# A change to a kernel

A Trainium2 kernel in Tile for eight cores. Each change is traced through the code before it is run; then its result is given, and at the end why.

## The inputs

From the reference program:

~~~python
kernel_name = 'mk_xattn_ffn_d1_seqx_r8_9e6e47'
~~~

The reference program's inputs, by name, type and shape, before any split over the cores:

~~~text
x: bfloat16 [16, 128, 256]
fside_S2_0: bfloat16 [128]
ctx_2048: bfloat16 [16, 128, 256]
L0_xattn_k: bfloat16 [16, 256]
L0_ffn_Wg: bfloat16 [16, 256]
L0_ffn_W1: bfloat16 [16, 176, 256]
L0_ffn_W3: bfloat16 [16, 176, 256]
L0_ffn_W2: bfloat16 [16, 256, 176]
L0_ffn_Ws1: bfloat16 [352, 256]
L0_ffn_Ws3: bfloat16 [352, 256]
L0_ffn_Ws2: bfloat16 [256, 352]
~~~

## The kernel

This version passes the check below. Lines that stand in the diff are not repeated here, as marked.

~~~python
# ... lines 1 to 5 stand in the diff
    get_dma_mask_from_physical,
    logical_to_physical_core_id,
)
AX = ("core_a", "core_b", "hbm")
BF = mybir.dt.bfloat16
F32 = mybir.dt.float32
ALU = mybir.AluOpType
# ... lines 13 to 18 stand in the diff
        "ctx_2048": (None, AX, None),
        "fside_S2_0": (AX,),
        "L0_xattn_k": (AX, None),
    }
def kernel(tc, ins, outs):
    nc = tc.nc
# ... lines 25 to 114 stand in the diff
            fill=1.0, base=0, channel_multiplier=1,
        )
        G.memset(J[:], 0.0)
        G.affine_select(
# ... lines 119 to 357 stand in the diff
~~~

## The check

Each version is built for the chip and then run in the instruction-level simulator with its race detector on. The run must end, and the outputs must be finite and agree with the reference within bounds. A version can fail by a data race, a semaphore race, a deadlock, NaN or inf, wrong values, a read of memory that it has not written, or a refusal by the build. The simulator fills memory that was never written with NaN and refuses most reads of bytes that still belong to an earlier tile. Tile gives a tile its slot at its first write; tiles of one tag take their slots in the order in which the code first writes them, while other ready work may be reordered; a deadlock over slots is found when the kernel is built.

## Change 1, to the kernel above

~~~diff
--- before.py
+++ after.py
@@ -1,5 +1,4 @@
 import concourse.bass as bass
-import concourse.tile as tile
 from concourse import mybir
 from concourse.libnrt import (
     PhysicalAddress,
@@ -13,6 +12,7 @@
 ACTF = mybir.ActivationFunctionType
 X = mybir.AxisListType.X
 GROUPS = [list(range(8))]
+NK = 22
 def input_shard_spec():
     return {
         "x": (None, AX, None),
@@ -25,90 +25,84 @@
     out = outs[0]
     V, S, G, PE, SP = nc.vector, nc.scalar, nc.gpsimd, nc.tensor, nc.sync
     x, ctx = ins["x"], ins["ctx_2048"]
-    kpad = nc.dram_tensor("kpad", [2, 512], BF)
-    gath = nc.dram_tensor("gath", [16, 128, 256], BF)
+    kpad = nc.dram_tensor("kpad", [512], BF)
+    gath = [nc.dram_tensor(f"gath{o}", [16, 8, 8, 256], BF) for o in range(2)]
+    pid = SP.partition_id()
     with tc.sbuf_pool(name="w", bufs=1) as wp, tc.sbuf_pool(
         name="s", bufs=2
-    ) as sp, tc.psum_pool(name="ps", bufs=1) as pp:
+    ) as sp, tc.psum_pool(name="ps", bufs=1) as pp, tc.manual_schedule():
+        HH = [1, 0]
+        dum = wp.tile([128, 512], BF, name="dum")
+        V.memset(dum[:], 0.0)
         xt = wp.tile([128, 2, 256], BF, name="xt")
         ct = wp.tile([128, 2, 256], BF, name="ct")
         skip = wp.tile([128, 2], BF, name="skip")
         Hk = wp.tile([128, 2, 256], BF, name="Hk")
-        z = wp.tile([2, 128], BF, name="z")
-        V.memset(z[:], 0.0)
-        for hh in range(2):
-            SP.dma_start(
-                out=xt[:, hh, :],
-                in_=x[:, 8 * hh : 8 * hh + 8, :].rearrange("b j d -> j b d"),
-            )
-        S.dma_start(out=kpad[:, 128:384], in_=ins["L0_xattn_k"][:, :])
-        S.dma_start(out=kpad[:, 0:128], in_=z[:])
-        for hh in range(2):
-            SP.dma_start(
-                out=ct[:, hh, :],
-                in_=ctx[:, 8 * hh : 8 * hh + 8, :].rearrange("b j d -> j b d"),
-            )
-        fs = ins["fside_S2_0"][:]
-        with nc.allow_non_contiguous_dma(reason="256 skip values"):
-            for hh in range(2):
-                G.dma_start(
-                    out=skip[:, hh : hh + 1],
-                    in_=bass.AP(
-                        tensor=fs.tensor, offset=8 * hh, ap=[[1, 8], [0, 16], [1, 1]]
-                    ),
-                )
-        kp = kpad[:, :]
-        S.dma_start(
-            out=Hk[:],
-            in_=bass.AP(tensor=kp.tensor, offset=1, ap=[[1, 128], [512, 2], [1, 256]]),
-        )
-        NI = 2816
+        def tok(src, o):
+            h = HH[o]
+            return src[:, 8 * h : 8 * h + 8, :].rearrange("b j d -> j b d")
+        SP.dma_start(out=xt[:, 0, :], in_=tok(x, 0))
+        S.dma_start(out=ct[:, 0, :], in_=tok(ctx, 0))
+        SP.dma_start(out=xt[:, 1, :], in_=tok(x, 1))
+        S.dma_start(out=ct[:, 1, :], in_=tok(ctx, 1))
+        kin = ins["L0_xattn_k"][:, :]
+        SP.dma_start(
+            out=Hk[:, 0, :],
+            in_=bass.AP(tensor=kin.tensor, offset=129, ap=[[1, 128], [1, 256]]),
+        )
+        SP.dma_start(
+            out=kpad[:].rearrange("(r c) -> r c", r=2),
+            in_=bass.AP(tensor=kin.tensor, offset=0, ap=[[0, 2], [1, 256]]),
+        )
         WgT = wp.tile([128, 2, 16], BF, name="WgT")
         Ws1T = wp.tile([128, 2, 352], BF, name="Ws1T")
         Ws3T = wp.tile([128, 2, 352], BF, name="Ws3T")
-        W1T = [wp.tile([128, 2, 704], BF, name=f"W1T{q}") for q in range(4)]
-        W3T = [wp.tile([128, 2, 704], BF, name=f"W3T{q}") for q in range(4)]
-        W2n = wp.tile([128, 2, NI], BF, name="W2n")
-        W2T = wp.tile([128, 22, 2, 128], BF, name="W2T")
+        KP = [(0, 4), (4, 10), (10, 16), (16, 22)]
+        W1T = [wp.tile([128, b - a, 2, 128], BF, name=f"W1T{a}") for a, b in KP]
+        W3T = [wp.tile([128, b - a, 2, 128], BF, name=f"W3T{a}") for a, b in KP]
+        W2n = wp.tile([128, 16, 2, 8, NK], BF, name="W2n")
+        W2p = wp.tile([128, 2, NK, 16, 8], BF, name="W2p")
+        W2T = wp.tile([128, NK, 2, 128], BF, name="W2T")
         Ws2n = wp.tile([128, 2, 384], BF, name="Ws2n")
         Ws2T = wp.tile([128, 3, 2, 128], BF, name="Ws2T")
-        w1 = ins["L0_ffn_W1"].rearrange("e i d -> (e i) d")
-        w3 = ins["L0_ffn_W3"].rearrange("e i d -> (e i) d")
-        w2 = ins["L0_ffn_W2"]
-        SP.dma_start_transpose(out=WgT[:], in_=ins["L0_ffn_Wg"][:, :])
+        V.memset(Ws2n[:, :, 352:384], 0.0)
+        w1 = ins["L0_ffn_W1"].rearrange("e (s k) d -> (e s) (k d)", k=NK)
+        w3 = ins["L0_ffn_W3"].rearrange("e (s k) d -> (e s) (k d)", k=NK)
         SP.dma_start_transpose(out=Ws1T[:], in_=ins["L0_ffn_Ws1"][:, :])
         SP.dma_start_transpose(out=Ws3T[:], in_=ins["L0_ffn_Ws3"][:, :])
-        V.memset(Ws2n[:, :, 352:384], 0.0)
-        def ld13(q):
-            SP.dma_start_transpose(out=W1T[q][:], in_=w1[q * 704 : (q + 1) * 704, :])
-            SP.dma_start_transpose(out=W3T[q][:], in_=w3[q * 704 : (q + 1) * 704, :])
-        ld13(0)
         SP.dma_start(
-            out=W2n[:].rearrange("p t (e i) -> p t e i", e=16),
-            in_=w2.rearrange("e (p t) i -> p t e i", t=2),
+            out=Hk[:, 1, :],
+            in_=bass.AP(tensor=kpad[:].tensor, offset=129, ap=[[1, 128], [1, 256]]),
+        )
+        SP.dma_start_transpose(out=WgT[:], in_=ins["L0_ffn_Wg"][:, :])
+        SP.dma_start(
+            out=W2n[:].rearrange("p e t s k -> p e (t s k)"),
+            in_=ins["L0_ffn_W2"].rearrange("e (p t) i -> p e (t i)", t=2),
         )
         SP.dma_start(
             out=Ws2n[:, :, 0:352],
             in_=ins["L0_ffn_Ws2"].rearrange("(p t) i -> p t i", t=2),
         )
-        ld13(1)
+        def ld13(q):
+            a, b = KP[q]
+            for W, w in ((W1T, w1), (W3T, w3)):
+                SP.dma_start_transpose(
+                    out=W[q][:].rearrange("p k c f -> p (k c) f"),
+                    in_=w[:, a * 256 : b * 256],
+                )
+        for q in range(4):
+            ld13(q)
         for t in range(2):
             SP.dma_start_transpose(out=Ws2T[:, :, t, :], in_=Ws2n[:, t, :])
-        ld13(2)
-        for t in range(2):
-            SP.dma_start_transpose(out=W2T[:, 0:11, t, :], in_=W2n[:, t, 0 : 11 * 128])
-        ld13(3)
-        for t in range(2):
-            SP.dma_start_transpose(
-                out=W2T[:, 11:22, t, :], in_=W2n[:, t, 11 * 128 : 22 * 128]
-            )
         I = wp.tile([128, 128], BF, name="I")
         J = wp.tile([128, 128], BF, name="J")
         Mf = wp.tile([128, 16], F32, name="Mf")
-        M = wp.tile([128, 8, 16], BF, name="M")
-        Sel = wp.tile([16, NI], BF, name="Sel")
-        tie = wp.tile([128, 16], F32, name="tie")
+        M = wp.tile([128, 2, 8, 16], BF, name="M")
+        Sel = wp.tile([16, 16, 8], BF, name="Sel")
+        tie = wp.tile([128, 2, 16], F32, name="tie")
         gm8 = wp.tile([128, 2, 8], F32, name="gm8")
+        mhalf = wp.tile([128, 2], F32, name="mhalf")
+        ebase = wp.tile([128, 32], F32, name="ebase")
         G.memset(I[:], 0.0)
         G.affine_select(
             out=I[:], in_=I[:], pattern=[[-1, 128]], compare_op=ALU.not_equal,
@@ -119,239 +113,390 @@
             out=J[:], in_=J[:], pattern=[[1, 128]], compare_op=ALU.not_equal,
             fill=1.0, base=-127, channel_multiplier=1,
         )
+        G.memset(mhalf[:], -0.5)
+        fs = ins["fside_S2_0"][:]
+        with nc.allow_non_contiguous_dma(reason="256 skip values"):
+            for o in range(2):
+                G.dma_start(
+                    out=skip[:, o : o + 1],
+                    in_=bass.AP(
+                        tensor=fs.tensor, offset=8 * HH[o], ap=[[1, 8], [0, 16], [1, 1]]
+                    ),
+                )
+        V.memset(gm8[:], -1.0)
+        for _ in range(10):
+            dps = pp.tile([128, 512], F32, name="dps", tag="au", bufs=4)
+            PE.matmul(dps[:], lhsT=dum[:, 0:128], rhs=dum[:], start=True, stop=True)
+        T = wp.tile([128, 2, 256], BF, name="T")
+        cT = wp.tile([128, 2, 2, 128], BF, name="cT")
+        vT = wp.tile([128, 2, 2, 128], BF, name="vT")
+        v = wp.tile([128, 2, 256], BF, name="v")
+        w = wp.tile([128, 2, 256], BF, name="wsk")
+        ss = wp.tile([128, 2, 256], BF, name="ss")
+        u = wp.tile([128, 2, 256], BF, name="u")
+        kv = wp.tile([128, 2, 2, 8, 8, 16], BF, name="kv")
+        P = wp.tile([128, 2, 2, 8, 8, 16], BF, name="P")
+        xn = pp.tile([128, 2, 256], F32, name="xn", tag="xn")
+        xs = wp.tile([128, 2, 256], F32, name="xs")
+        hn = wp.tile([128, 2, 256], BF, name="hn")
+        xnT = wp.tile([128, 2, 2, 128], BF, name="xnT")
+        midb = pp.tile([128, 2, 256], F32, name="midb", tag="mid")
+        tpb = pp.tile([128, 4, 2, 128], BF, name="tpb", tag="tp")
+        turn = {"mid": 0, "tp": 0}
+        def mid():
+            turn["mid"] += 1
+            return midb[:, turn["mid"] % 2, :]
+        def tpt():
+            turn["tp"] += 1
+            return tpb[:, turn["tp"] % 4]
+        def hankel(o):
+            G.affine_select(
+                out=Hk[:, o, 0:128], in_=Hk[:, o, 0:128], pattern=[[1, 128]],
+                compare_op=ALU.is_ge, fill=0.0, base=-127, channel_multiplier=1,
+            )
+            Tp = mid()
+            PE.matmul(Tp, lhsT=J[:], rhs=Hk[:, o, :], start=True, stop=True)
+            S.copy(T[:, o, :], Tp)
+        def transp(dst, src, eng):
+            tp = tpt()
+            for c in range(2):
+                PE.transpose(tp[:, c, :], src[:, c * 128 : (c + 1) * 128], I[:])
+            if eng is S:
+                S.copy(dst, tp)
+            else:
+                eng.tensor_copy(dst, tp)
+        def norm(dst, src, mv, r):
+            V.tensor_scalar(dst, src, mv[:, 0:1], r, op0=ALU.subtract, op1=ALU.mult)
+        def mkkv(o, c):
+            V.tensor_tensor(
+                kv[:, o, c],
+                vT[:, o, c, :].rearrange("p (i b) -> p i b", b=16)
+                .unsqueeze(2).to_broadcast([128, 8, 8, 16]),
+                cT[:, o, c, :].rearrange("p (j b) -> p j b", b=16)
+                .unsqueeze(1).to_broadcast([128, 8, 8, 16]),
+                op=ALU.mult,
+            )
+        def conv(o, lc, ih):
+            y = pp.tile([128, 4, 8, 16], F32, name="y", tag="au", bufs=4)
+            isl = slice(4 * ih, 4 * ih + 4)
+            if lc == 0:
+                PE.matmul(y[:], lhsT=T[:, o, 0:128], rhs=kv[:, o, 0, isl],
+                          start=True, stop=True)
+            else:
+                PE.matmul(y[:], lhsT=T[:, o, 128:256], rhs=kv[:, o, 0, isl],
+                          start=True, stop=False)
+                PE.matmul(y[:], lhsT=T[:, o, 0:128], rhs=kv[:, o, 1, isl],
+                          start=False, stop=True)
+            return y
+        def evac(y):
+            yb = sp.tile([128, 4, 8, 16], BF, name="yb", bufs=3)
+            S.copy(yb[:], y[:])
+            return yb
+        def mulx(o, lc, ih, yb):
+            V.tensor_tensor(
+                P[:, o, lc, 4 * ih : 4 * ih + 4],
+                yb[:],
+                cT[:, o, lc, 64 * ih : 64 * ih + 64]
+                .rearrange("p (i b) -> p i b", b=16)
+                .unsqueeze(2).to_broadcast([128, 4, 8, 16]),
+                op=ALU.mult,
+            )
+        def xn0(o):
+            PE.matmul(xn[:, o, :], lhsT=I[:], rhs=xt[:, o, :], start=(o == 0), stop=False,
+                      skip_group_check=True)
+        def summ(o, lc, stop):
+            for i in range(8):
+                PE.matmul(
+                    xn[:, o, lc * 128 : (lc + 1) * 128],
+                    lhsT=P[:, o, lc, i].rearrange("p j b -> p (j b)"),
+                    rhs=I[:], start=False, stop=(stop and i == 7),
+                    skip_group_check=True,
+                )
+        def skipsum(o):
+            Sp = mid()
+            PE.matmul(Sp, lhsT=M[:, o].rearrange("p j b -> p (j b)"), rhs=w[:, o, :],
+                      start=True, stop=True)
+            S.copy(ss[:, o, :], Sp)
+            G.tensor_tensor(u[:, o, :], ss[:, o, :], ct[:, o, :], op=ALU.mult)
+        def addu(o):
+            PE.matmul(xn[:, o, :], lhsT=I[:], rhs=u[:, o, :], start=False, stop=False,
+                      skip_group_check=True)
+        def w2perm(t, a, b):
+            G.tensor_copy(
+                W2p[:, t, a:b],
+                W2n[:, :, t, :, a:b].rearrange("p e s k -> p k e s"),
+            )
+        st = wp.tile([128, 2, 6], F32, name="st")
+        mv = wp.tile([128, 2, 2], F32, name="mv")
+        ve = wp.tile([128, 2], F32, name="ve")
+        rr = wp.tile([128, 2], F32, name="rr")
+        for o in range(2):
+            V.bn_stats(st[:, o, :], xt[:, o, :])
+            V.bn_aggr(mv[:, o, :], st[:, o, :])
+            V.tensor_scalar(ve[:, o : o + 1], mv[:, o, 1:2], 1e-5, None, op0=ALU.add)
+            G.tensor_tensor(rr[:, o : o + 1], ve[:, o : o + 1], mhalf[:, 0:1], op=ALU.pow)
         V.tensor_reduce(
             out=Mf[:], in_=I[:].rearrange("p (j b) -> p b j", b=16), axis=X, op=ALU.add
         )
-        V.tensor_copy(M[:], Mf[:].unsqueeze(1).to_broadcast([128, 8, 16]))
+        for o in range(2):
+            norm(v[:, o, :], xt[:, o, :], mv[:, o, :], rr[:, o : o + 1])
+        hankel(0)
+        transp(cT[:, 0], ct[:, 0, :], S)
+        transp(vT[:, 0], v[:, 0, :], V)
+        transp(cT[:, 1], ct[:, 1, :], S)
+        transp(vT[:, 1], v[:, 1, :], S)
+        hankel(1)
+        for o in range(2):
+            G.tensor_tensor(
+                M[:, o], Mf[:].unsqueeze(1).to_broadcast([128, 8, 16]),
+                skip[:, o : o + 1].unsqueeze(2).to_broadcast([128, 8, 16]), op=ALU.mult,
+            )
+        for o in range(2):
+            G.tensor_tensor(w[:, o, :], v[:, o, :], ct[:, o, :], op=ALU.mult)
+        mkkv(0, 0)
+        mkkv(0, 1)
+        xn0(0)
+        xn0(1)
+        y00, y01 = conv(0, 0, 0), conv(0, 0, 1)
+        y10, y11 = conv(0, 1, 0), conv(0, 1, 1)
+        b00, b01 = evac(y00), evac(y01)
+        mulx(0, 0, 0, b00)
+        skipsum(0)
+        mkkv(1, 0)
+        b10 = evac(y10)
+        mulx(0, 0, 1, b01)
+        b11 = evac(y11)
+        z00, z01 = conv(1, 0, 0), conv(1, 0, 1)
+        summ(0, 0, False)
+        mulx(0, 1, 0, b10)
+        mulx(0, 1, 1, b11)
+        skipsum(1)
+        mkkv(1, 1)
+        c00, c01 = evac(z00), evac(z01)
+        addu(0)
+        summ(0, 1, True)
+        z10, z11 = conv(1, 1, 0), conv(1, 1, 1)
+        mulx(1, 0, 0, c00)
+        st2 = wp.tile([128, 2, 6], F32, name="st2")
+        mv2 = wp.tile([128, 2, 2], F32, name="mv2")
+        ve2 = wp.tile([128, 2], F32, name="ve2")
+        rr2 = wp.tile([128, 2], F32, name="rr2")
+        def ln2a(o):
+            V.bn_stats(st2[:, o, :], xn[:, o, :])
+            V.bn_aggr(mv2[:, o, :], st2[:, o, :])
+            V.tensor_scalar(ve2[:, o : o + 1], mv2[:, o, 1:2], 1e-5, None, op0=ALU.add)
+            G.tensor_tensor(rr2[:, o : o + 1], ve2[:, o : o + 1], mhalf[:, 0:1], op=ALU.pow)
+        def ln2b(o):
+            norm(hn[:, o, :], xn[:, o, :], mv2[:, o, :], rr2[:, o : o + 1])
+        def xnt(o):
+            tp = tpt()
+            for c in range(2):
+                PE.transpose(tp[:, c, :], hn[:, o, c * 128 : (c + 1) * 128], I[:])
+            S.copy(xnT[:, :, o, :], tp)
+        for t in range(2):
+            w2perm(t, 0, 6)
+        ln2a(0)
+        for t in range(2):
+            w2perm(t, 6, 11)
+        c10 = evac(z10)
+        mulx(1, 0, 1, c01)
+        summ(1, 0, False)
+        c11 = evac(z11)
+        ln2b(0)
+        mulx(1, 1, 0, c10)
+        mulx(1, 1, 1, c11)
+        addu(1)
+        xnt(0)
+        summ(1, 1, True)
+        H = wp.tile([128, NK + 3, 256], BF, name="H")
+        xr = xnT[:].rearrange("p c h t -> p c (h t)")
+        SH = [(0, 128), (128, 128), (256, 96)]
+        def piece(k):
+            for q, (a, b) in enumerate(KP):
+                if a <= k < b:
+                    return q, k - a
+        def up(ps, slot, wt, n, toks):
+            for c in range(2):
+                PE.matmul(ps[0:n, slot, toks], lhsT=wt(c), rhs=xr[:, c, toks],
+                          start=(c == 0), stop=(c == 1))
+        def sh_up(ps, s, toks):
+            lo, n = SH[s]
+            up(ps, 0, lambda c: Ws1T[:, c, lo : lo + n], n, toks)
+            up(ps, 1, lambda c: Ws3T[:, c, lo : lo + n], n, toks)
+        def r_up(ps, W, kk, toks):
+            for s in range(2):
+                q, kl = piece(2 * kk + s)
+                up(ps, s, lambda c: W[q][:, kl, c, :], 128, toks)
+        A, B, AB = slice(0, 128), slice(128, 256), slice(0, 256)
+        def au(nm):
+            return pp.tile([128, 2, 256], F32, name=nm, tag="au", bufs=4)
+        sa = [au("sau") for _ in range(3)]
+        for s in range(3):
+            sh_up(sa[s], s, A)
+        a0 = au("a")
+        r_up(a0, W1T, 0, A)
+        ln2a(1)
+        S.copy(xs[:, 0, :], xn[:, 0, :])
+        ln2b(1)
+        xnt(1)
+        S.copy(xs[:, 1, :], xn[:, 1, :])
+        G.memset(ebase[:], 2.718281828459045)
+        G.iota(tie[:], pattern=[[0, 2], [1, 16]], base=0, channel_multiplier=0,
+               allow_small_or_imprecise_dtypes=True)
+        V.tensor_scalar(tie[:], tie[:], -(2.0**-22), 1.0, op0=ALU.mult, op1=ALU.add)
         G.memset(Sel[:], 1.0)
         G.affine_select(
-            out=Sel[:], in_=Sel[:], pattern=[[1, NI]], compare_op=ALU.is_ge,
-            fill=0.0, base=0, channel_multiplier=-176,
-        )
-        G.affine_select(
-            out=Sel[:], in_=Sel[:], pattern=[[-1, NI]], compare_op=ALU.is_ge,
-            fill=0.0, base=175, channel_multiplier=176,
-        )
-        G.iota(tie[:], pattern=[[1, 16]], base=0, channel_multiplier=0,
-               allow_small_or_imprecise_dtypes=True)
-        V.tensor_scalar(tie[:], tie[:], -(2.0**-22), 1.0, op0=ALU.mult, op1=ALU.add)
-        V.memset(gm8[:], -1.0)
-        mhalf = wp.tile([128, 1], F32, name="mhalf")
-        G.memset(mhalf[:], -0.5)
-        T = wp.tile([128, 2, 256], BF, name="T")
-        Tp = pp.tile([128, 2, 256], F32, name="Tp", tag="au", bufs=4)
-        PE.matmul(Tp[:], lhsT=J[:], rhs=Hk[:], start=True, stop=True)
-        S.copy(T[:], Tp[:])
-        cT = wp.tile([128, 2, 2, 128], BF, name="cT")
-        vT = wp.tile([128, 2, 2, 128], BF, name="vT")
-        xn = pp.tile([128, 2, 256], F32, name="xn", tag="x", bufs=2)
-        Sp = pp.tile([128, 2, 256], F32, name="Sp", tag="x", bufs=2)
-        xs = wp.tile([128, 2, 256], F32, name="xs")
-        xnT = wp.tile([128, 2, 2, 128], BF, name="xnT")
-        def rstd_of(mv, nm):
-            r = sp.tile([128, 1], F32, name=nm)
-            ve = sp.tile([128, 1], F32, name=nm + "e")
-            V.tensor_scalar(ve[:], mv[:, 1:2], 1e-5, None, op0=ALU.add)
-            G.tensor_tensor(r[:], ve[:], mhalf[:], op=ALU.pow)
-            return r
-        def stats(src, nm):
-            st = sp.tile([128, 6], F32, name=nm + "st")
-            V.bn_stats(st[:], src)
-            mv = sp.tile([128, 2], F32, name=nm + "mv")
-            V.bn_aggr(mv[:], st[:])
-            return mv
-        for hh in range(2):
-            tp = pp.tile([128, 2, 128], BF, name="tp", tag="tp")
+            out=Sel[:], in_=Sel[:], pattern=[[-1, 16], [0, 8]], compare_op=ALU.is_equal,
+            fill=0.0, base=0, channel_multiplier=1,
+        )
+        lg = mid()[:, 0:32].rearrange("p (o f) -> p o f", o=2)
+        for o in range(2):
             for c in range(2):
-                PE.transpose(tp[:, c, :], ct[:, hh, c * 128 : (c + 1) * 128], I[:])
-            S.copy(cT[:, hh, :, :], tp[:])
-        for hh in range(2):
-            mv = stats(xt[:, hh, :], "a")
-            r = rstd_of(mv, "ar")
-            v = sp.tile([128, 256], BF, name="v")
-            V.tensor_scalar(
-                v[:], xt[:, hh, :], mv[:, 0:1], r[:], op0=ALU.subtract, op1=ALU.mult
-            )
-            tp = pp.tile([128, 2, 128], BF, name="tp", tag="tp")
-            for c in range(2):
-                PE.transpose(tp[:, c, :], v[:, c * 128 : (c + 1) * 128], I[:])
-            V.tensor_copy(vT[:, hh, :, :], tp[:])
-            kv = sp.tile([128, 2, 8, 8, 16], BF, name="kv")
-            for c in range(2):
-                V.tensor_tensor(
-                    kv[:, c],
-                    vT[:, hh, c, :].rearrange("p (i b) -> p i b", b=16)
-                    .unsqueeze(2).to_broadcast([128, 8, 8, 16]),
-                    cT[:, hh, c, :].rearrange("p (j b) -> p j b", b=16)
-                    .unsqueeze(1).to_broadcast([128, 8, 8, 16]),
-                    op=ALU.mult,
+                PE.matmul(lg[:, o, :], lhsT=xnT[:, c, o, :], rhs=WgT[:, c, :],
+                          start=(c == 0), stop=(c == 1))
+        for s in range(3):
+            sh_up(sa[s], s, B)
+        r_up(a0, W1T, 0, B)
+        mx = wp.tile([128, 2], F32, name="mx")
+        zz = wp.tile([128, 2, 16], F32, name="zz")
+        e = wp.tile([128, 2, 16], F32, name="e")
+        sm = wp.tile([128, 2], F32, name="sm")
+        rs = wp.tile([128, 2], F32, name="rs")
+        pn = wp.tile([128, 2, 16], F32, name="pn")
+        mk = wp.tile([128, 2, 16], F32, name="mk")
+        g8 = wp.tile([128, 2, 8], F32, name="g8")
+        t8 = wp.tile([128, 2, 8], F32, name="t8")
+        cw = wp.tile([128, 2, 16], BF, name="cw")
+        cTk = wp.tile([16, 2, 128], BF, name="cTk")
+        cb = wp.tile([128, 256], BF, name="cb")
+        V.tensor_reduce(out=mx[:], in_=lg, axis=X, op=ALU.max)
+        V.tensor_tensor(zz[:], lg, mx[:].unsqueeze(2).to_broadcast([128, 2, 16]),
+                        op=ALU.subtract)
+        G.tensor_tensor(e[:], ebase[:].rearrange("p (o f) -> p o f", o=2), zz[:], op=ALU.pow)
+        def sh_act(s):
+            n = SH[s][1]
+            g = sp.tile([128, 256], BF, name="sg", bufs=3)
+            S.activation(g[0:n], sa[s][0:n, 0, :], ACTF.Silu)
+            V.tensor_tensor(H[0:n, NK + s, :], sa[s][0:n, 1, :], g[0:n], op=ALU.mult)
+        sh_act(0)
+        V.tensor_reduce(out=sm[:], in_=e[:], axis=X, op=ALU.add)
+        V.reciprocal(rs[:], sm[:])
+        V.tensor_tensor(pn[:], e[:], tie[:], op=ALU.mult)
+        V.tensor_tensor(pn[:], pn[:], rs[:].unsqueeze(2).to_broadcast([128, 2, 16]),
+                        op=ALU.mult)
+        V.tensor_reduce(
+            out=gm8[:, :, 0:4], in_=pn[:].rearrange("p o (g s) -> p o g s", s=4),
+            axis=X, op=ALU.max,
+        )
+        for o in range(2):
+            V.max(out=g8[:, o, :], in_=gm8[:, o, :])
+        sh_act(1)
+        for o in range(2):
+            V.scalar_tensor_tensor(
+                mk[:, o].rearrange("p (g s) -> p g s", s=4),
+                gm8[:, o, 0:4].unsqueeze(2).to_broadcast([128, 4, 4]),
+                g8[:, o, 1:2],
+                pn[:, o].rearrange("p (g s) -> p g s", s=4),
+                op0=ALU.is_ge, op1=ALU.mult,
+            )
+        for o in range(2):
+            V.max(out=t8[:, o, :], in_=mk[:, o])
+        sh_act(2)
+        for o in range(2):
+            V.scalar_tensor_tensor(cw[:, o], mk[:, o], t8[:, o, 3:4], mk[:, o],
+                                   op0=ALU.is_ge, op1=ALU.mult)
+        for t in range(2):
+            w2perm(t, 11, 17)
+            w2perm(t, 17, 22)
+        for a, b in ((0, 11), (11, 22)):
+            for t in range(2):
+                SP.dma_start_transpose(
+                    out=W2T[:, a:b, t, :],
+                    in_=W2p[:, t, a:b].rearrange("p k e s -> p (k e s)"),
                 )
-            w = sp.tile([128, 256], BF, name="w")
-            V.scalar_tensor_tensor(
-                w[:], v[:], skip[:, hh : hh + 1], ct[:, hh, :], op0=ALU.mult, op1=ALU.mult
-            )
-            PE.matmul(Sp[:, hh, :], lhsT=M[:].rearrange("p j b -> p (j b)"), rhs=w[:],
-                      start=True, stop=True)
-            u = sp.tile([128, 256], BF, name="u")
-            V.tensor_tensor(u[:], Sp[:, hh, :], ct[:, hh, :], op=ALU.mult)
-            PE.matmul(xn[:, hh, :], lhsT=I[:], rhs=xt[:, hh, :], start=True, stop=False)
-            PE.matmul(xn[:, hh, :], lhsT=I[:], rhs=u[:], start=False, stop=False)
-            for lc in range(2):
-                P = sp.tile([128, 8, 8, 16], BF, name="P")
-                for ih in range(2):
-                    y = pp.tile([128, 4, 8, 16], F32, name="y", tag="au", bufs=4)
-                    isl = slice(4 * ih, 4 * ih + 4)
-                    if lc == 0:
-                        PE.matmul(y[:], lhsT=T[:, hh, 0:128], rhs=kv[:, 0, isl],
-                                  start=True, stop=True)
+        def combine():
+            ctp = tpt()[0:16]
+            for o in range(2):
+                PE.transpose(ctp[:, o, :], cw[:, o], I[:])
+            V.tensor_copy(cTk[:], ctp)
+            cbp = mid()
+            PE.matmul(cbp, lhsT=Sel[:].rearrange("e f s -> e (f s)"),
+                      rhs=cTk[:].rearrange("e o t -> e (o t)"), start=True, stop=True)
+            S.copy(cb[:], cbp)
+        def weigh(kk):
+            hp = H[:, 2 * kk : 2 * kk + 2, :]
+            V.tensor_tensor(hp, hp, cb[:].unsqueeze(1).to_broadcast([128, 2, 256]),
+                            op=ALU.mult)
+        LAG = 3
+        for kk in range(NK // 2):
+            if kk == 0:
+                a = a0
+            else:
+                a = au("a")
+                r_up(a, W1T, kk, AB)
+            b = au("b")
+            r_up(b, W3T, kk, AB)
+            g = sp.tile([128, 2, 256], BF, name="g", bufs=3)
+            S.activation(g[:], a[:], ACTF.Silu)
+            V.tensor_tensor(H[:, 2 * kk : 2 * kk + 2, :], b[:], g[:], op=ALU.mult)
+            if kk == 1:
+                combine()
+            if kk >= LAG:
+                weigh(kk - LAG)
+        for kk in range(NK // 2 - LAG, NK // 2):
+            weigh(kk)
+        op_ = pp.tile([128, 2, 256], F32, name="op", tag="op")
+        ot = wp.tile([128, 2, 256], BF, name="ot")
+        def down(k, n, w2sel, o, first, last):
+            PE.matmul(
+                op_[:, o, :], lhsT=H[0:n, k, o * 128 : (o + 1) * 128],
+                rhs=w2sel.rearrange("p t q -> p (t q)"), start=first, stop=last,
+            )
+        for o in range(2):
+            for s, (_, n) in enumerate(SH):
+                down(NK + s, n, Ws2T[0:n, s], o, s == 0, False)
+            for k in range(NK):
+                down(k, 128, W2T[:, k], o, False, k == NK - 1)
+            V.tensor_tensor(
+                ot[:, o, :].rearrange("p (q t) -> p q t", t=2),
+                op_[:, o, :].rearrange("p (t q) -> p q t", t=2),
+                xs[:, o, :].rearrange("p (q t) -> p q t", t=2),
+                op=ALU.add,
+            )
+        done = wp.tile([128, 2], BF, name="done")
+        G.tensor_copy(done[:], W2T[:, NK - 1, :, 0])
+        with tc.collective(
+            replica_groups=GROUPS,
+            shared_outs=[gath[0][:, :, :, :], gath[1][:, :, :, :], done[:]],
+            sems=2,
+        ) as cc:
+            for o in range(2):
+                recv = cc.sems[o]
+                h = HH[o]
+                for arm in tc.SwitchCoreId([mybir.EngineType.Pool], n=256):
+                    r = arm.logical % 8
+                    base = arm.logical - r
+                    p0 = logical_to_physical_core_id(base, arm.node_id_4)
+                    if r == 0:
+                        tot = 0
+                        for q in range(1, 8):
+                            ph = logical_to_physical_core_id(base + q, arm.node_id_4)
+                            tot += bin(get_dma_mask_from_physical(ph, p0)).count("1")
+                        cc.wait_entry_barrier(synchronizes=[gath[o][:, :, :, :]])
+                        cc.wait_inc(recv, tot, acquire=[gath[o][:, :, :, :]])
                     else:
-                        PE.matmul(y[:], lhsT=T[:, hh, 128:256], rhs=kv[:, 0, isl],
-                                  start=True, stop=False)
-                        PE.matmul(y[:], lhsT=T[:, hh, 0:128], rhs=kv[:, 1, isl],
-                                  start=False, stop=True)
-                    V.tensor_tensor(
-                        P[:, isl],
-                        y[:],
-                        cT[:, hh, lc, 64 * ih : 64 * ih + 64]
-                        .rearrange("p (i b) -> p i b", b=16)
-                        .unsqueeze(2).to_broadcast([128, 4, 8, 16]),
-                        op=ALU.mult,
-                    )
-                for i in range(8):
-                    PE.matmul(
-                        xn[:, hh, lc * 128 : (lc + 1) * 128],
-                        lhsT=P[:, i].rearrange("p j b -> p (j b)"),
-                        rhs=I[:], start=False, stop=(lc == 1 and i == 7),
-                    )
-            mv = stats(xn[:, hh, :], "b")
-            r = rstd_of(mv, "br")
-            h = sp.tile([128, 256], BF, name="hn")
-            V.tensor_scalar(
-                h[:], xn[:, hh, :], mv[:, 0:1], r[:], op0=ALU.subtract, op1=ALU.mult
-            )
-            S.copy(xs[:, hh, :], xn[:, hh, :])
-            tp = pp.tile([128, 2, 128], BF, name="tp", tag="tp")
-            for c in range(2):
-                PE.transpose(tp[:, c, :], h[:, c * 128 : (c + 1) * 128], I[:])
-            S.copy(xnT[:, :, hh, :], tp[:])
-        cTk = wp.tile([16, 2, 128], BF, name="cTk")
-        for hh in range(2):
-            lg = pp.tile([128, 16], F32, name="lg", tag="tp")
-            for c in range(2):
-                PE.matmul(lg[:], lhsT=xnT[:, c, hh, :], rhs=WgT[:, c, :],
-                          start=(c == 0), stop=(c == 1))
-            nm = sp.tile([128, 1], F32, name="nm")
-            V.tensor_reduce(out=nm[:], in_=lg[:], axis=X, op=ALU.max, negate=True)
-            e = sp.tile([128, 16], F32, name="e")
-            ssum = sp.tile([128, 1], F32, name="ssum")
-            S.activation(e[:], lg[:], ACTF.Exp, bias=nm[:], accum_out=ssum[:])
-            rs = sp.tile([128, 1], F32, name="rs")
-            V.reciprocal(rs[:], ssum[:])
-            pn = sp.tile([128, 16], F32, name="pn")
-            V.scalar_tensor_tensor(pn[:], e[:], rs[:], tie[:], op0=ALU.mult, op1=ALU.mult)
-            V.tensor_reduce(
-                out=gm8[:, hh, 0:4], in_=pn[:].rearrange("p (g s) -> p g s", s=4),
-                axis=X, op=ALU.max,
-            )
-            g8 = sp.tile([128, 8], F32, name="g8")
-            V.max(out=g8[:], in_=gm8[:, hh, :])
-            mk = sp.tile([128, 16], F32, name="mk")
-            V.scalar_tensor_tensor(
-                mk[:].rearrange("p (g s) -> p g s", s=4),
-                gm8[:, hh, 0:4].unsqueeze(2).to_broadcast([128, 4, 4]),
-                g8[:, 1:2],
-                pn[:].rearrange("p (g s) -> p g s", s=4),
-                op0=ALU.is_ge, op1=ALU.mult,
-            )
-            t8 = sp.tile([128, 8], F32, name="t8")
-            V.max(out=t8[:], in_=mk[:])
-            cw = sp.tile([128, 16], BF, name="cw")
-            V.scalar_tensor_tensor(cw[:], mk[:], t8[:, 3:4], mk[:], op0=ALU.is_ge,
-                                   op1=ALU.mult)
-            ctp = pp.tile([16, 128], BF, name="ctp", tag="tp")
-            PE.transpose(ctp[:], cw[:], I[:])
-            V.tensor_copy(cTk[:, hh, :], ctp[:])
-        op_ = pp.tile([128, 2, 256], F32, name="op", tag="out")
-        H = wp.tile([128, 25, 256], BF, name="H")
-        xr = xnT[:].rearrange("p c h t -> p c (h t)")
-        def up(ps, slot, wT, lo, n):
-            for c in range(2):
-                PE.matmul(ps[0:n, slot, :], lhsT=wT[:, c, lo : lo + n], rhs=xr[:, c, :],
-                          start=(c == 0), stop=(c == 1))
-        def up_routed(ps, slot, W, k):
-            lo = k * 128
-            q, r = divmod(lo, 704)
-            n0 = min(128, 704 - r)
-            up(ps, slot, W[q], r, n0)
-            if n0 < 128:
-                for c in range(2):
-                    PE.matmul(ps[n0:128, slot, :], lhsT=W[q + 1][:, c, 0 : 128 - n0],
-                              rhs=xr[:, c, :], start=(c == 0), stop=(c == 1))
-        def down(k, n, w2sel, first, last):
-            for hh in range(2):
-                PE.matmul(
-                    op_[:, hh, :], lhsT=H[0:n, k, hh * 128 : (hh + 1) * 128],
-                    rhs=w2sel, start=(first and hh == 0), stop=last,
-                    skip_group_check=True,
+                        pa = PhysicalAddress.from_phys(p0, node_id=arm.node_id_4)
+                        cc.remote_dma(
+                            gath[o][:, r, :, :].rearrange("b j d -> j b d"),
+                            ot[:, o, :],
+                            remote_sem=recv, pid=pa.pnc, routing_id=pa.rid,
+                            dma_engine_mask=get_dma_mask_from_physical(arm.pa.phys, p0),
+                        )
+                ov = out.rearrange("b (r h j) d -> b r h j d", r=8, h=2)
+                SP.dma_start(
+                    out=ov[:, 0, h].rearrange("b j d -> j b d"), in_=ot[:, o, :],
+                    cond=(pid == 0),
                 )
-        for s, (lo, n) in enumerate([(0, 128), (128, 128), (256, 96)]):
-            au = pp.tile([128, 2, 256], F32, name="sau", tag="au", bufs=4)
-            up(au, 0, Ws1T, lo, n)
-            up(au, 1, Ws3T, lo, n)
-            g = sp.tile([128, 256], BF, name="sg")
-            S.activation(g[0:n], au[0:n, 0, :], ACTF.Silu)
-            V.tensor_tensor(H[0:n, 22 + s, :], au[0:n, 1, :], g[0:n], op=ALU.mult)
-        for kk in range(11):
-            a = pp.tile([128, 2, 256], F32, name="a", tag="au", bufs=4)
-            b = pp.tile([128, 2, 256], F32, name="b", tag="au", bufs=4)
-            cbp = pp.tile([128, 2, 256], F32, name="cbp", tag="x", bufs=2)
-            for s in range(2):
-                up_routed(a, s, W1T, 2 * kk + s)
-            for s in range(2):
-                up_routed(b, s, W3T, 2 * kk + s)
-            for s in range(2):
-                k = 2 * kk + s
-                PE.matmul(cbp[:, s, :], lhsT=Sel[:, k * 128 : (k + 1) * 128],
-                          rhs=cTk[:].rearrange("p h t -> p (h t)"), start=True, stop=True)
-            cb = sp.tile([128, 2, 256], BF, name="cb")
-            S.copy(cb[:], cbp[:])
-            g = sp.tile([128, 2, 256], BF, name="g")
-            S.activation(g[:], a[:], ACTF.Silu)
-            t = sp.tile([128, 2, 256], BF, name="t")
-            V.tensor_tensor(t[:], b[:], cb[:], op=ALU.mult)
-            V.tensor_tensor(H[:, 2 * kk : 2 * kk + 2, :], t[:], g[:], op=ALU.mult)
-        for s, n in enumerate([128, 128, 96]):
-            down(22 + s, n, Ws2T[0:n, s].rearrange("p t q -> p (t q)"), s == 0, False)
-        for k in range(22):
-            down(k, 128, W2T[:, k].rearrange("p t q -> p (t q)"), False, k == 21)
-        ot = wp.tile([128, 2, 256], BF, name="ot")
-        for hh in range(2):
-            V.tensor_tensor(
-                ot[:, hh, :].rearrange("p (q t) -> p q t", t=2),
-                op_[:, hh, :].rearrange("p (t q) -> p q t", t=2),
-                xs[:, hh, :].rearrange("p (q t) -> p q t", t=2),
-                op=ALU.add,
-            )
-        with tc.collective(replica_groups=GROUPS, shared_outs=[W2T[:], gath[:, :, :]], sems=1) as cc:
-            (recv,) = cc.sems
-            for arm in tc.SwitchCoreId([mybir.EngineType.Pool], n=256):
-                r = arm.logical % 8
-                p0 = logical_to_physical_core_id(arm.logical - r, arm.node_id_4)
-                pa = PhysicalAddress.from_phys(p0, node_id=arm.node_id_4)
-                mask = get_dma_mask_from_physical(arm.pa.phys, p0)
-                for hh in range(2):
-                    lo = 16 * r + 8 * hh
-                    cc.remote_dma(
-                        gath[:, lo : lo + 8, :].rearrange("b j d -> j b d"),
-                        ot[:, hh, :],
-                        remote_sem=recv, pid=pa.pnc, routing_id=pa.rid,
-                        dma_engine_mask=mask,
-                    )
-                if r == 0:
-                    tot = 0
-                    for rr in range(8):
-                        ph = logical_to_physical_core_id(arm.logical + rr, arm.node_id_4)
-                        tot += 2 * bin(get_dma_mask_from_physical(ph, p0)).count("1")
-                    cc.wait_inc(recv, tot, acquire=[gath[:, :, :]])
-            pid = SP.partition_id()
-            SP.dma_start(out=out[:, :, :], in_=gath[:, :, :], cond=(pid == 0))
+                SP.dma_start(
+                    out=ov[:, 1:8, h], in_=gath[o][:, 1:8], cond=(pid == 0),
+                )
~~~

### Trace

1. Hunks in order.
- Header: drops `import concourse.tile as tile`; adds `NK = 22`.
- Buffers and loads: `kpad` becomes [512], `gath` becomes two DRAM tensors, `manual_schedule()` is entered, half order is `HH = [1, 0]`, and the Hankel source is rebuilt.
- Weights: W1T/W3T are regrouped by `KP`; W2p/W2T are laid out as (k, e, s).
- Constants: M gains a half axis, Sel is [16,16,8], `ebase` is new.
- PSUM: tags `au` (4), `xn`, `mid`, `tp`, `op`.
- Body: straight-line convolution, gate by `pow`, `weigh` after the up products, per-half down.
- Tail: `done`, two semaphores, `wait_entry_barrier`, a local store for core 0.

2. Is any use of the removed module left? Every old call is `wp.tile`, `sp.tile` or `pp.tile`, a pool method. No bare `tile.` appears in the printed code.

3. Hankel values. The old code gave Hk[p,h,f] = k[h, p+f-127], zero below. For o=0, h=1, the flat offset is 256+p+f-127 = 129+p+f, which is the new `offset=129`; its maximum is 129+127+255 = 511, the last of 512. For o=1, `ap=[[0, 2], [1, 256]]` stores row 0 twice in `kpad`, so offset 129 reads the second copy wherever p+f≥127. Below that, both halves hold finite foreign values, which `affine_select` with `base=-127, channel_multiplier=1` zeroes in columns 0..127; columns from 128 always meet p+f≥127. The read of `kpad` after its write must wait on completion, since the Trainium skill's DMA page says the same queue does not order them. Both name the same DRAM tensor, and dependencies are tracked by access, so the wait is generated.

4. PSUM count: au 4, xn 2×256×4 = 2048 B = 1 bank, mid 1, tpb 4×2×128×2 = 2048 B = 1, op 1. The sum is 8 of 8.

5. Slots of `au`. Ten `dps` tiles have one writer each and no reader. y00..y11 take four slots; z00 and z01 come after `evac(y00)`, `evac(y01)`; z10 and z11 come after b10 and b11. `sau`×3 and a0 follow all four z evacuations. At kk=0, b needs one slot, and sa[0] is read by `sh_act(0)` earlier; at kk=1, a and b need two more, and sa[1] and sa[2] are also read already; at kk=2, a needs one more, and a0 is free after its Silu. At kk=10 the tiles of kk=8 are read already. Every release stands before its demand in code order, so no cycle arises.

6. Slots of `yb`, three. The fourth, b11, needs `mulx(0, 0, 0, b00)`, already issued. c00 needs b01 and c01 needs b10: both multiplied. c10 needs b11: multiplied. c11 needs c00: `mulx(1, 0, 0, c00)` stands earlier.

7. Does `xn` accumulate properly with one start? `xn0(0)` has start=True: the PSUM page says it clears the bits of the whole bank on the written quadrants, then sets columns 0..255. `xn0(1)` without start finds columns 256..511 clear, so it overwrites and sets. No later matmul on this bank starts, so all `summ` and `addu` add. Each half gets x, u and both lc sums: for o=0 `summ(0,0)`, `addu(0)`, `summ(0,1)`, then `ln2a(0)`; for o=1 likewise before `ln2a(1)`. `ln2b(0)` reads half 0 between writes of half 1 in the same bank; same-bank pairs of two engines within a tensor are serialized, and half 0's own sums have ended with `summ(0,1)` before the read.

8. Shared `mid` and `tp` banks. Slices of mid go 1,0,1,0,1,0 for Tp, Tp, Sp, Sp, lg, cbp. Only lg accumulates, with c=0 and c=1 adjacent and no other mid matmul between, so no start clears an open group. The tp bank only holds transposes. In `up`, each slot and token range finishes both c before the next start. In `op_`, half 1's start clears bits after half 0 has ended; its data stays.

9. Weight layout. i = s·22+k. W1's view is (e s) rows by (k d) columns, so the transpose gives W[q][p, k, c, (e s)] with d = c·128+p. W2n is (e t s k); `w2perm` yields (k e s), and the transpose gives W2T[(e s), k, t, p]. H[:, k] therefore has partition e·8+s in both. Piece edges 4, 10, 16, 22 are even; k=0 is piece 0, k=10 is piece 2 at 0, k=21 is piece 3 at 5. `Sel` keeps 1 where partition equals expert, repeated 8 times, so `cb` row e·8+s is expert e's weight for every k. `weigh` runs kk-3 from kk=3 and then 8, 9, 10: all eleven pairs, once. `combine()` at kk=1 precedes the first.

10. Unwritten bytes? H's third shared chunk uses rows 0..95 only, in both write and `down`. Ws2n's columns 352..383 are memset. W2perm ranges 0-6, 6-11, 11-17, 17-22 cover 22. `gm8` slots 4..7 are -1. No hole.

11. Operands. GpSimd takes M, w, u, e, W2p, done: all SBUF (`ss` is evacuated first). Vector instructions with PSUM have one PSUM input each (zz: lg; H: sa or b; ot: op_). `rr` and `e` use pow on GpSimd with `mhalf` and `ebase` written earlier. Skip moved into M: sum of Mf·skip·(v·ct) equals the old product. The new bf16 rounding of y and ss is of the size of P's own rounding; a flipped expert choice is possible, but no line makes it certain.

12. Tail. Core 0 no longer sends to itself; its half goes out by `ov[:, 0, h]`, which is `out` row 8·h+j of r=0. Senders r=1..7 do one transfer per half, and `tot` sums seven mask counts: equal. Each half has its own semaphore, so half 1's increments cannot meet half 0's wait. `ov[:, 1:8, h]` and `gath[o][:, 1:8]` are both [16,7,8,256].

13. Could a remote write reach core 0 during its transposes? `done` reads column 0 of chunk 21 for both t, so it waits for the last two transposes. The pass serializes transposes against remote sends, and the ready signal waits on `done`. Earlier transposes have nearly the whole kernel to land, although `done` names only the last. The hang condition also needs a cycle of writes.

14. Does core 0 learn that its peers may write? `wait_entry_barrier(synchronizes=...)` is called per half before each `wait_inc`. The Trainium skill does not say what a second call does; nothing printed contradicts it.

15. Weighing: no certain fault stands. The riskiest new access is the remote write into `gath[o]` read by SP; `cc.wait_inc(recv, tot, acquire=[gath[o][:, :, :, :]])` with its own semaphore closes it. Remaining doubt lies in the twice-called barrier and in rounding at the gate. The forecast is that the version passes.

Verdict before the run: it passes the check (chance of passing: 75 in 100).

### Result

The version passed the check.

## Why change 1 passed

A near version read memory that it had not written, or went out of bounds:

~~~text
concourse.bass_interp.WorkerFailure: Worker process crashed during simulation: 1 (exit code 1), 2 (exit code 1), 3 (exit code 1), 4 (exit code 1), 5 (exit code 1), 6 (exit code 1), 7 (exit code 1), 8 (exit code 1)
Worker 1 raised RuntimeError: Attempt to read data for sbuf tensor W2p_131 (id: 23) accessed memory that's uninitialized
(The other workers' errors are in this exception's `raised`, and on stderr.)
~~~

From that version to this one:

~~~diff
--- before.py
+++ after.py
@@ -95,10 +95,4 @@
         for t in range(2):
             SP.dma_start_transpose(out=Ws2T[:, :, t, :], in_=Ws2n[:, t, :])
-        for a, b in ((0, 11), (11, 22)):
-            for t in range(2):
-                SP.dma_start_transpose(
-                    out=W2T[:, a:b, t, :],
-                    in_=W2p[:, t, a:b].rearrange("p k e s -> p (k e s)"),
-                )
         I = wp.tile([128, 128], BF, name="I")
         J = wp.tile([128, 128], BF, name="J")
@@ -300,5 +294,9 @@
                 PE.transpose(tp[:, c, :], hn[:, o, c * 128 : (c + 1) * 128], I[:])
             S.copy(xnT[:, :, o, :], tp)
+        for t in range(2):
+            w2perm(t, 0, 6)
         ln2a(0)
+        for t in range(2):
+            w2perm(t, 6, 11)
         c10 = evac(z10)
         mulx(1, 0, 1, c01)
@@ -409,6 +407,12 @@
                                    op0=ALU.is_ge, op1=ALU.mult)
         for t in range(2):
-            for a in (0, 6, 11, 17):
-                w2perm(t, a, {0: 6, 6: 11, 11: 17, 17: 22}[a])
+            w2perm(t, 11, 17)
+            w2perm(t, 17, 22)
+        for a, b in ((0, 11), (11, 22)):
+            for t in range(2):
+                SP.dma_start_transpose(
+                    out=W2T[:, a:b, t, :],
+                    in_=W2p[:, t, a:b].rearrange("p k e s -> p (k e s)"),
+                )
         def combine():
             ctp = tpt()[0:16]
~~~

The place where the near version broke is `W2p`, which GpSimd fills by `w2perm` and SP transposes into `W2T`. The transposes read `W2p[:, t, a:b]` for (0, 11) and (11, 22). In this version they stand after `w2perm(t, 0, 6)`, `w2perm(t, 6, 11)`, `w2perm(t, 11, 17)` and `w2perm(t, 17, 22)` for both t, so every byte read has an earlier writer in the code and the dependency tracker makes SP wait for it.

The near version put the same four transposes right after the `Ws2T` transposes, before any `w2perm`. Dependencies come from the accesses already traced, so such a read had no producer to wait for. Its message says so: `sbuf tensor W2p_131` "accessed memory that's uninitialized". The differing lines are that block's removal above and its return after `w2perm(t, 17, 22)`, together with the moved permutes.

The rule is that a read waits only for writes that the code issues before it. It comes from the tile framework's access tracking, and the message fits it.

The other new risk, the gathered halves, is closed by `cc.wait_inc(recv, tot, acquire=[gath[o][:, :, :, :]])`: core 0's later store from `gath[o]` waits for the declared count.

On a chip. No chip run of this version is shown, and a pass in the simulator leaves that open.

The trace in hindsight. The forecast was right. Step 10 decided it only in part: "W2perm ranges 0-6, 6-11, 11-17, 17-22 cover 22" proves coverage, which the near version had too; what matters is that the calls filling each range precede the transposes that read it, and the trace never says this. Step 15 names the `gath` read as riskiest, while the near run points to `W2p`.

Step 13 is right that `done` waits for the last two transposes, but "Earlier transposes have nearly the whole kernel to land" is false for the pair that writes `W2T[:, 0:11]`: in the code it stands directly before that last pair, and it reads what `w2perm(t, 6, 11)` writes in the middle of the kernel.

Step 14 rested on unknown behaviour of a second `wait_entry_barrier`; the pass settles that doubt for the checker, and the gate's rounding for these inputs.

To carry over. When a new staging buffer sits between a load and a transpose, check for each read that every call filling the bytes it reads stands in the code before it, not merely that the calls together cover the buffer's range.
